# Two-deep ring for the one-hot tiles in the edge-counting phase

A Trainium2 kernel in raw Bass, reviewed for correctness before it was run.

## The reference

~~~python
import numpy as np
import jax
import jax.numpy as jnp
def _softmax(x, axis=-1):
    return jax.nn.softmax(x, axis=axis)
def _gelu(x):
    return jax.nn.gelu(x, approximate=True)
def _silu(x):
    return jax.nn.silu(x)
def _sigmoid(x):
    return jax.nn.sigmoid(x)
def _layernorm(x, axis=-1, eps=1e-05):
    m = jnp.mean(x, axis=axis, keepdims=True)
    v = jnp.var(x, axis=axis, keepdims=True)
    return (x - m) / jnp.sqrt(v + eps)
def _scatter_add(tgt, idx, src, axis=0):
    return tgt.at[idx].add(src)
def _segment_sum(src, seg, n):
    return jax.ops.segment_sum(src, seg, n)
kernel_name = 'mk_gnn_resnorm_d2_gnn_r16_efde8f'
def setup_inputs(seed: int=0):
    np.random.seed(seed)
    _w = jnp.asarray
    def _rec_inputs():
        import jax
        import jax.numpy as jnp
        _gk = jax.random.key(seed)
        x = -6.415e-05 + 1 * jax.random.normal(jax.random.fold_in(_gk, 1), (625, 1024), jnp.float32)
        src = jax.random.randint(jax.random.fold_in(_gk, 2), (20000,), 0, 625, jnp.int32)
        dst = jax.random.randint(jax.random.fold_in(_gk, 3), (20000,), 0, 625, jnp.int32)
        _o = jnp.argsort(dst, stable=True)
        src = src[_o]
        dst = dst[_o]
        edge_type_8 = jax.random.randint(jax.random.fold_in(_gk, 13), (20000,), 0, 8, jnp.int32)
        return (x, src, dst, edge_type_8)
    x, src, dst, edge_type_8 = _rec_inputs()
    def _L0_gnn_setup():
        import jax, jax.numpy as jnp
        import numpy as np
        NEG_SLOPE = 0.1
        EPS = 1e-05
        key = jax.random.key(seed)
        k1, k2, k3, k4, k5 = jax.random.split(key, 5)
        N, E, DIN, DOUT = (625, 10000, 1024, 1024)
        x = jax.random.normal(k1, (N, DIN), dtype=jnp.float32)
        W = jax.random.normal(k2, (DIN, DOUT), dtype=jnp.float32) * 0.02
        a = jax.random.normal(k3, (1, 2 * DOUT), dtype=jnp.float32) * 0.02
        src = jax.random.randint(k4, (E,), 0, N, dtype=jnp.int64)
        dst = jax.random.randint(k5, (E,), 0, N, dtype=jnp.int64)
        return {'x': x, 'W': W, 'a': a, 'src': src, 'dst': dst}
    _L0_gnn_all = _L0_gnn_setup()
    _L0_gnn_in = {k: v for k, v in _L0_gnn_all.items() if k in ('W', 'a')}
    del _L0_gnn_all
    def _L1_gnn_setup():
        import jax, jax.numpy as jnp
        import numpy as np
        N, D, R, E = (625, 1024, 8, 5000)
        def _rgcn(x, edge_index, edge_type, weight, root, bias):
            src, dst = (edge_index[0], edge_index[1])
            msgs = x[src]
            out = x @ root + bias
            n = x.shape[0]
            for r in range(weight.shape[0]):
                mask = (edge_type == r).astype(x.dtype)
                sums = jax.ops.segment_sum(msgs * mask[:, None], dst, num_segments=n)
                cnt = jax.ops.segment_sum(mask, dst, num_segments=n)
                mean = sums / jnp.maximum(cnt, 1.0)[:, None]
                out = out + mean @ weight[r]
            return out
        key = jax.random.key(seed)
        ks = jax.random.split(key, 8)
        s = 1.0 / np.sqrt(D)
        x = jax.random.normal(ks[0], (N, D), dtype=jnp.float32)
        edge_index = jax.random.randint(ks[1], (2, E), 0, N, dtype=jnp.int64)
        edge_type = jax.random.randint(ks[2], (E,), 0, R, dtype=jnp.int64)
        weight = jax.random.normal(ks[3], (R, D, D), dtype=jnp.float32) * s
        root = jax.random.normal(ks[4], (D, D), dtype=jnp.float32) * s
        bias = jnp.zeros((D,), dtype=jnp.float32)
        w_gate = jax.random.normal(ks[5], (2 * D, D), dtype=jnp.float32) * (1.0 / np.sqrt(2 * D))
        b_gate = jnp.zeros((D,), dtype=jnp.float32)
        return {'x': x, 'edge_index': edge_index, 'edge_type': edge_type, 'weight': weight, 'root': root, 'bias': bias, 'w_gate': w_gate, 'b_gate': b_gate}
    _L1_gnn_all = _L1_gnn_setup()
    _L1_gnn_in = {k: v for k, v in _L1_gnn_all.items() if k in ('weight', 'root', 'bias', 'w_gate', 'b_gate')}
    del _L1_gnn_all
    return {'x': x, 'src': src, 'dst': dst, 'edge_type_8': edge_type_8, 'L0_gnn_W': _L0_gnn_in['W'], 'L0_gnn_a': _L0_gnn_in['a'], 'L1_gnn_weight': _L1_gnn_in['weight'], 'L1_gnn_root': _L1_gnn_in['root'], 'L1_gnn_bias': _L1_gnn_in['bias'], 'L1_gnn_w_gate': _L1_gnn_in['w_gate'], 'L1_gnn_b_gate': _L1_gnn_in['b_gate']}
def reference(x, src, dst, edge_type_8, L0_gnn_W, L0_gnn_a, L1_gnn_weight, L1_gnn_root, L1_gnn_bias, L1_gnn_w_gate, L1_gnn_b_gate):
    import jax
    import jax.numpy as jnp
    def _L0_gnn_ref(x, W, a, src, dst):
        import jax, jax.numpy as jnp
        import numpy as np
        NEG_SLOPE = 0.1
        EPS = 1e-05
        N = x.shape[0]
        d = W.shape[1]
        h = x @ W
        a_l, a_r = (a[0, :d], a[0, d:])
        al = h @ a_l
        ar = h @ a_r
        e = jnp.exp(-jax.nn.leaky_relu(al[src] + ar[dst], negative_slope=NEG_SLOPE))
        rowsum = jax.ops.segment_sum(e, src, num_segments=N)
        h_prime = jax.ops.segment_sum(e[:, None] * h[dst], src, num_segments=N)
        h_prime = h_prime / (rowsum[:, None] + EPS)
        return jax.nn.elu(h_prime)
    def _L1_gnn_ref(x, edge_index, edge_type, weight, root, bias, w_gate, b_gate):
        import jax, jax.numpy as jnp
        import numpy as np
        N, D, R, E = (625, 1024, 8, 5000)
        def _rgcn(x, edge_index, edge_type, weight, root, bias):
            src, dst = (edge_index[0], edge_index[1])
            msgs = x[src]
            out = x @ root + bias
            n = x.shape[0]
            for r in range(weight.shape[0]):
                mask = (edge_type == r).astype(x.dtype)
                sums = jax.ops.segment_sum(msgs * mask[:, None], dst, num_segments=n)
                cnt = jax.ops.segment_sum(mask, dst, num_segments=n)
                mean = sums / jnp.maximum(cnt, 1.0)[:, None]
                out = out + mean @ weight[r]
            return out
        u = _rgcn(x, edge_index, edge_type, weight, root, bias)
        z = jnp.concatenate([u, x], axis=1) @ w_gate + b_gate
        h = jnp.tanh(u) * z + x * (1.0 - z)
        return h
    edge_index = jnp.stack([src, dst])
    x = _layernorm(x + _L0_gnn_ref(x, L0_gnn_W, L0_gnn_a, src, dst), axis=-1)
    x = _layernorm(x + _L1_gnn_ref(x, edge_index, edge_type_8, L1_gnn_weight, L1_gnn_root, L1_gnn_bias, L1_gnn_w_gate, L1_gnn_b_gate), axis=-1)
    return x
_drawn_inputs = setup_inputs
def setup_inputs(seed=0):
    import zlib
    import numpy as np
    out = dict(_drawn_inputs(seed))
    spreads = {'L1_gnn_bias': (0.0, 0.1), 'L1_gnn_b_gate': (0.0, 0.1)}
    factors = {}
    for name, (base, spread) in spreads.items():
        noise = np.random.default_rng([zlib.crc32(name.encode()), seed]).standard_normal(out[name].shape)
        drawn = base * np.exp(spread * noise) if base else spread * noise
        out[name] = jnp.asarray(drawn.astype(out[name].dtype))
    for name, factor in factors.items():
        out[name] = (out[name] * factor).astype(out[name].dtype)
    return out
~~~

## The kernel before

This version passed the check below.

Parts that the change does not touch are left out, as marked.

~~~python
import concourse.bass as bass
from concourse import mybir
from contextlib import ExitStack
def gat_rgcn_kernel(nc, dst_cols, src_cols, type_cols, dst_units, xT, x, weights, a, bias, b_gate, counts_dram, out):
    f32 = mybir.dt.float32
    f32r = mybir.dt.float32r
    bf16 = mybir.dt.bfloat16
    f16 = mybir.dt.float16
    i32 = mybir.dt.int32
    i16 = mybir.dt.int16
    ALU = mybir.AluOpType
    ACT = mybir.ActivationFunctionType
    X = mybir.AxisListType.X
    ds = bass.ds
    N, D = x.shape
    P = 128
    KT = D // P
    NT = -(-N // P)
    NP = NT * P
    H2 = D // 2
    R = counts_dram.shape[0]
    EPS = 1e-5
    SLOPE = 0.1
    FLT_MAX = 3.4028234e38
    TILES = dst_cols.shape[1]
    PAIR = 2
    UNITS = dst_units.shape[0]
    WIN = P // R
    WINDOWS = NP // WIN
    HALF_W = WINDOWS // 2
    SUM_W = 5
    SPLIT = 320
    NE = N + N % 2
    NCOL = [(0, SPLIT), (SPLIT, NE - SPLIT)]
    RING = 4
    STEPS = R + 1
    ITEMS = 2 + 2 * KT
    GB = 3
    MEANS = 2 * KT
    def rows(t):
        return P if t < NT - 1 else N - P * (NT - 1)
    ctx = ExitStack()
    with ctx:
        def sem(name):
            return ctx.enter_context(nc.semaphore(name))
        def sb(name, shape, dt, where=ctx):
            return where.enter_context(nc.sbuf_tensor(name, shape, dt))
        M_hi = [sb("M_hi0", [P, KT, NP], f32r)]
        M_lo = [sb("M_lo0", [P, KT, NP], f32r)]
        w_raw = [sb(f"w_raw{b}", [P, H2], f32) for b in range(RING)]
        w_hi = [sb(f"w_hi{b}", [P, H2], f32r) for b in range(RING)]
        w_lo = [sb(f"w_lo{b}", [P, H2], f32r) for b in range(RING)]
        ident = sb("ident", [P, P], f32)
        ones = sb("ones", [P, P], f32)
        ones_r = sb("ones_r", [P, P], f32r)
        eps_col = sb("eps_col", [P, 1], f32)
        alr = sb("alr", [P, 2 * NT], f32)
        rowsum = sb("rowsum", [P, NT], f32)
        mv = sb("mv", [P, NT, 2], f32)
        rstd = sb("rstd", [P, NT], f32)
        stats = sb("stats", [P, 2, 2, 6], f32)
        with ExitStack() as counting:
            sb("under_M_lo1", [P, KT, NP], f32, counting)
            ints = sb("ints", [P, 3, TILES], i32, counting)
            src_f = sb("src_f", [P, TILES], f32, counting)
            q_f = sb("q_f", [P, TILES], f32, counting)
            type_f = sb("type_f", [P, TILES], f32, counting)
            units_i = sb("units_i", [UNITS, PAIR * P], i32, counting)
            unit_mm = sb("unit_mm", [UNITS, 2], f32, counting)
            unit_diag = sb("unit_diag", [UNITS, 2, UNITS + 1], f32, counting)
            iota_up = sb("iota_up", [P, UNITS], f32, counting)
            iota_down = sb("iota_down", [P, UNITS], f32, counting)
            reach = sb("reach", [WINDOWS, 2, UNITS], f32, counting)
            lohi = sb("lohi", [WINDOWS, 4], f32, counting)
            lohi_row = sb("lohi_row", [1, 2 * WINDOWS], i32, counting)
            win_edge = sb("win_edge", [P, 2], f32, counting)
            part_col = sb("part_col", [P, 1], f32, counting)
            win_base = sb("win_base", [P, WINDOWS], f32, counting)
            iota_node = sb("iota_node", [P, NP], f16, counting)
            zeros = sb("zeros", [P, P], bf16, counting)
            iota_i = sb("iota_i", [P, NP], i32, counting)
            hot_src = [sb(f"hot_src{s}", [P, NP], bf16, counting) for s in range(PAIR)]
            hot_q = [sb(f"hot_q{s}", [P, P], bf16, counting) for s in range(PAIR)]
            win_sb = [sb(f"win_sb{b}", [P, NP], f32, counting) for b in range(2)]
        M1 = sb("M1", [P, 2, KT, NP], f32r)
        M_lo.append(M1[:, 0, :, :])
        M_hi.append(M1[:, 1, :, :])
        h_parts = M1[:, :, :, :].rearrange("p s a b -> p s (a b)").rearrange("p s (l t n) -> p (s l) t n", l=2, t=NT)
        def h_part(low, half, t, p=P):
            return h_parts[0:p, ds(2 * half + low, 1), t, :].rearrange("p o n -> p (o n)")
        with ExitStack() as early:
            counts = sb("counts", [P, NT, R, NP], i16, early)
            counts_all = sb("counts_all", [P, NT, NP], f32, early)
            count_f = sb("count_f", [P, NT, SUM_W * WIN], f32, early)
            count_sum = sb("count_sum", [P, NT, SUM_W * WIN], f32, early)
            junk = sb("junk", [P, 2, H2], f32, early)
            dots = sb("dots", [P, 4 * NT], f32, early)
            diag = sb("diag", [P, NT, P], f32, early)
            a_bc = sb("a_bc", [P, 2 * D], f32, early)
            with ExitStack() as first:
                xT_raw = sb("xT_raw", [P, KT, N], f32, first)
            att = sb("att", [P, NT, NP], f32, early)
        with ExitStack() as late:
            x1_hi = sb("x1_hi", [P, NT, D], f32r, late)
            x1_lo = sb("x1_lo", [P, NT, D], f32r, late)
            u = sb("u", [P, NT, D], f32, late)
            bias_bc = sb("bias_bc", [P, D], f32, late)
            bg_bc = sb("bg_bc", [P, D], f32, late)
            with ExitStack() as elu:
                gt = [sb(f"gt{b}", [P, D], f32, elu) for b in range(2)]
                et = [sb(f"et{b}", [P, D], f32, elu) for b in range(2)]
            with ExitStack() as agg:
                C_hi = sb("C_hi", [P, NT, NP], f32r, agg)
                inv = sb("inv", [P, NE], f32, agg)
                mt = [sb(f"mt{b}", [P, SPLIT], f32, agg) for b in range(4)]
                c16 = sb("c16", [P, NT, NP], i16, agg)
            with ExitStack() as final:
                xf = sb("xf", [P, NT, D], f32, final)
                zt = [sb(f"zt{b}", [P, H2], f32, final) for b in range(2)]
        ps = ctx.enter_context(nc.psum_tensor("ps", [P, 8 * H2], f32))
        def bank(b, p=P, c0=0, c=H2):
            return ps[0:p, b * H2 + c0:b * H2 + c0 + c]
        def pair(b, p=P):
            return ps[0:p, 2 * b * H2:2 * (b + 1) * H2]
        edges_here = sem("edges_here")
        xT_here = [sem(f"xT_here{k}") for k in range(KT)]
        a_here = sem("a_here")
        bias_here = sem("bias_here")
        x_here = sem("x_here")
        raw_here = [sem(f"raw_here{b}") for b in range(RING)]
        w_hi_done = sem("w_hi_done")
        w_lo_done = sem("w_lo_done")
        w_used = sem("w_used")
# ... lines 134 to 142 left out
        row_done = sem("row_done")
        built = [sem(f"built{s}") for s in range(PAIR)]
        slot_free = [sem(f"slot_free{s}") for s in range(PAIR)]
        window_counted = sem("window_counted")
        window_copied = sem("window_copied")
# ... lines 148 to 198 left out
        SEG_W = 0
        SEG_U = 2
        SEG_G = SEG_U + 2 * STEPS
        SEGS = SEG_G + 4
        BANKS_G = NT * (SEG_G)
# ... lines 204 to 224 left out
        def _(sp):
            def load_chunk(n, k, at=None, first=False):
                if not first:
                    sp.wait_ge(w_lo_done, 8 * n + k - RING + 1)
                r0, c0 = at or chunk_rows(n, k)
                sp.dma_start(w_raw[k % RING][:, :], weights[ds(r0, P), c0:c0 + H2]).then_inc(raw_here[k % RING], 16)
            def load_ahead(n, last=False):
                for k in range(KT):
# ... lines 233 to 257 left out
            def step_loads(i, last):
# ... lines 259 to 264 left out
                if not last:
                    sp.wait_ge(C_ready, i + 1)
                    sp.dma_start(c16[:, :, :], counts_dram[ds(i + 1, 1), :, :, :].rearrange("o m p n -> p (o m) n"))\
                      .then_inc(c16_here, 16)
            with sp.Fori(0, R // 2 - 1) as j:
# ... lines 270 to 280 left out
        def _(pool):
            steps = [0]
            def step(ins):
                steps[0] += 1
                ins.then_inc(pool_step, 1)
                pool.wait_ge(pool_step, steps[0])
            pool.sem_inc(m_lo_done, 4)
            pool.iota(iota_i[:, :], pattern=[[1, NP]], base=0, channel_multiplier=0).then_inc(pool_consts, 1)
            pool.iota(part_col[:, :], pattern=[[0, 1]], base=0, channel_multiplier=1,
                      allow_small_or_imprecise_dtypes=True).then_inc(pool_consts, 1)
            pool.iota(iota_up[:, :], pattern=[[1, UNITS]], base=1, channel_multiplier=0,
                      allow_small_or_imprecise_dtypes=True).then_inc(pool_consts, 1)
            pool.iota(iota_down[:, :], pattern=[[-1, UNITS]], base=1000, channel_multiplier=0,
                      allow_small_or_imprecise_dtypes=True).then_inc(pool_consts, 1)
            pool.iota(win_base[:, :], pattern=[[P, WINDOWS]], base=0, channel_multiplier=0,
                      allow_small_or_imprecise_dtypes=True).then_inc(pool_consts, 1)
            def split_chunk(n, k):
# ... lines 298 to 306 left out
            def add_relations(half, v):
                pool.wait_ge(turned_read, 2 * (HALF_W * half + v + 1) + 1)
                cols = ds((HALF_W * half + v + 1 - SUM_W) * WIN, SUM_W * WIN)
                n = [(v + 1) // SUM_W * 2 * R - 2 * R]
                def ordered(ins):
# ... lines 312 to 367 left out
        def _(act):
            act.sem_inc(window_copied, 1)
            act.sem_inc(turned_read, 1)
            def split_chunk(n, k, first=False):
                act.wait_ge(raw_here[k % RING], 32 * n + 16 * (k // RING) + 16)
# ... lines 373 to 390 left out
            def place(w, part):
                blocks = [(0, NT - 1), (NT - 1, NT)][part]
                act.wait_ge(turned, 2 * w + part + 1)
                nc.scalar.copy(counts[:, blocks[0]:blocks[1], :, ds(WIN * w, WIN)],
                               bank(7, c=(blocks[1] - blocks[0]) * P).rearrange("p (m d r) -> p m r d", d=WIN, r=R))\
                  .then_inc(turned_read, 1)
            with act.Fori(0, 2) as half:
                for v in range(HALF_W):
                    w = HALF_W * half + v
                    act.wait_ge(window_counted, w + 1)
                    nc.scalar.copy(win_sb[v % 2][:, :].rearrange("p (b n) -> p b n", b=2),
                                   ps[:, 5 * H2:7 * H2].rearrange("p (b n) -> p b n", b=2)[:, :, 0:SPLIT])\
                      .then_inc(window_copied, 1)
                    if v:
# ... lines 405 to 410 left out
                for t in range(NT):
                    act.wait_ge(u_ready, NT * half + t + 1)
                    nc.scalar.copy(h_part(0, half, t, rows(t)), bank(t, rows(t))).then_inc(h_hi_done, 1)
            act.wait_ge(ar_bcast, 1)
            act.wait_ge(diag_done, 1)
            for t in range(NT):
                nc.scalar.activation(att[0:rows(t), t, :].rearrange("p (b n) -> p b n", b=2),
                                     ps[0:rows(t), 5 * H2:7 * H2].rearrange("p (b n) -> p b n", b=2)[:, :, 0:SPLIT],
                                     ACT.Identity, bias=alr[0:rows(t), t:t + 1]).then_inc(sum_done, 1)
            for t in range(NT):
# ... lines 421 to 448 left out
            for half in range(2):
                split_ahead(SEG_U + 2 * R + half)
                for t, kh in [(t, kh) for t in range(NT) for kh in range(2)][half * NT:(half + 1) * NT]:
                    act.wait_ge(xt2_ready, 2 * (2 * t + kh) + 1)
                    nc.scalar.copy(M_hi[1][:, 4 * kh:4 * kh + 4, t * P:t * P + rows(t)],
                                   bank(5 + 2 * (2 * t + kh) % GB).rearrange("p (k n) -> p k n", k=4)[:, :, 0:rows(t)])\
                      .then_inc(xt2_hi_done, 1)
            split_ahead(SEG_G)
            for t in range(NT):
                for kh in range(2):
                    it = 2 * t + kh
                    act.wait_ge(uT_ready, it + 1)
                    nc.scalar.copy(M_hi[0][:, 4 * kh:4 * kh + 4, t * P:t * P + rows(t)],
                                   bank(5 + it % GB).rearrange("p (k n) -> p k n", k=4)[:, :, 0:rows(t)])\
                      .then_inc(uT_hi_done, 1)
            split_ahead(SEG_G + 1)
# ... lines 465 to 473 left out
        def _(dve):
# ... lines 475 to 479 left out
            v = nc.vector
            dve.sem_inc(u_drained, NT)
            dve.sem_inc(g_drained, 3)
            v.memset(ones[:, :], 1.0)
            v.memset(zeros[:, :], 0.0)
            v.memset(ones_r[:, :].bitcast(f32), 1.0)
            v.memset(eps_col[:, :], EPS)
            v.memset(rowsum[:, :], 1.0)
            v.memset(mv[:, :, :], 1.0)
            step(v.memset(dots[:, :], 0.0))
            dve.wait_ge(pool_consts, 5)
            step(v.tensor_copy(iota_node[:, :], iota_i[:, :]))
            step(v.tensor_scalar(ident[:, :], iota_node[:, 0:P], part_col[:, :], None, ALU.is_equal))
            v.tensor_scalar(win_edge[:, 0:1], part_col[:, :], float(WIN), None, ALU.mult)
            step(v.tensor_scalar(win_edge[:, 1:2], part_col[:, :], float(WIN), float(WIN - 1), ALU.mult, ALU.add))
            dve.wait_ge(edges_here, 64)
            v.tensor_reduce(unit_mm[:, 0:1], units_i[:, :], X, ALU.max)
            step(v.tensor_reduce(unit_mm[:, 1:2], units_i[:, :], X, ALU.min))
            for c in range(2):
                d = v.tensor_scalar(unit_diag[:, c, 0:UNITS], ident[0:UNITS, 0:UNITS], unit_mm[:, c:c + 1], None, ALU.mult)
            d.then_inc(units_diag_done, 1)
            v.tensor_copy(src_f[:, :], ints[:, 1, :])
            step(v.tensor_copy(q_f[:, :], ints[:, 0, :]))
            step(v.tensor_copy(type_f[:, :], ints[:, 2, :]))
            step(v.scalar_tensor_tensor(q_f[:, :], q_f[:, :], float(R), type_f[:, :], ALU.mult, ALU.add))
            dve.wait_ge(units_bcast, 1)
            step(v.scalar_tensor_tensor(reach[:, 0, :], ps[0:WINDOWS, 4 * H2:4 * H2 + UNITS], win_edge[0:WINDOWS, 0:1],
                                        iota_down[0:WINDOWS, :], ALU.is_ge, ALU.mult))
            step(v.scalar_tensor_tensor(reach[:, 1, :], ps[0:WINDOWS, 5 * H2:5 * H2 + UNITS], win_edge[0:WINDOWS, 1:2],
                                        iota_up[0:WINDOWS, :], ALU.is_le, ALU.mult))
            step(v.tensor_reduce(lohi[:, 0:2], reach[:, :, :], X, ALU.max))
            step(v.tensor_scalar(lohi[:, 2:3], lohi[:, 0:1], -1.0, 1000.0, ALU.mult, ALU.add))
            v.tensor_scalar(lohi[:, 3:4], lohi[:, 2:3], 1.0, lohi[:, 1:2], ALU.add, ALU.max).then_inc(lohi_done, 1)
            dve.wait_ge(lohi_turned, 1)
            v.tensor_copy(lohi_row[:, 0:WINDOWS], ps[0:1, 6 * H2:6 * H2 + WINDOWS])
            v.tensor_copy(lohi_row[:, WINDOWS:2 * WINDOWS], ps[0:1, 7 * H2:7 * H2 + WINDOWS]).then_inc(row_done, 1)
            dve.wait_ge(row_done, 1)
            turn = dve.alloc_register("dve_turn")
            dve.reg_mov(turn, 0)
            with dve.Fori(0, 2) as half:
                for v_ in range(HALF_W):
                    w = HALF_W * half + v_
                    lo = dve.value_load(lohi_row[0:1, ds(w, 1)], min_val=0, max_val=UNITS - 1)
                    hi = dve.value_load(lohi_row[0:1, ds(w + WINDOWS, 1)], min_val=1, max_val=UNITS)
                    with dve.Fori(lo, hi) as unit:
                        dve.reg_add(turn, turn, 1)
                        n = dve.snap(turn, min_val=1, max_val=WINDOWS * UNITS)
                        for s in range(PAIR):
                            col = ds(unit * PAIR + s, 1)
                            dve.wait_ge(slot_free[s], n)
                            v.tensor_scalar(hot_src[s][:, :], iota_node[:, :], src_f[:, col], None, ALU.is_equal)
                            v.tensor_scalar(hot_q[s][:, :], iota_node[:, 0:P], win_base[:, ds(w, 1)], q_f[:, col],
                                            ALU.add, ALU.is_equal).then_inc(built[s], 1)
                for t in range(NT):
                    r = slice(0, rows(t))
                    dve.wait_ge(h_hi_done, NT * half + t + 1)
                    if t == 0:
                        dve.wait_ge(a_here, 16)
                    for lr in range(2):
                        v.scalar_tensor_tensor(junk[r, lr, :], bank(t, rows(t)), 1.0, a_bc[r, ds(half * H2 + lr * D, H2)],
                                               ALU.mult, ALU.mult, accum_out=dots[r, ds(half * 2 * NT + lr * NT + t, 1)])
                    v.tensor_tensor(h_part(1, half, t, rows(t)), bank(t, rows(t)), h_part(0, half, t, rows(t)).bitcast(f32),
                                    ALU.subtract).then_inc(u_drained, 1)
                    dve.wait_ge(u_drained, NT * half + t + 1 + NT)
            step(v.tensor_tensor(alr[:, :], dots[:, 0:2 * NT], dots[:, 2 * NT:4 * NT], ALU.add))
            for t in range(NT):
                d = v.tensor_scalar(diag[:, t, :], ident[:, :], alr[:, NT + t:NT + t + 1], None, ALU.mult)
            d.then_inc(diag_done, 1)
            for t in range(NT):
                r = slice(0, rows(t))
                dve.wait_ge(sum_done, t + 1)
                v.scalar_tensor_tensor(att[r, t, :], att[r, t, :], SLOPE, att[r, t, :], ALU.mult, ALU.max)\
                    .then_inc(leaky_done, 1)
            dve.wait_ge(summed, 2 * HALF_W // SUM_W * 2 * R)
            for t in range(NT):
                r = slice(0, rows(t))
                dve.wait_ge(exp_done, t + 1)
                v.scalar_tensor_tensor(att[r, t, :], att[r, t, :], FLT_MAX, counts_all[r, t, :], ALU.min, ALU.mult,
                                       accum_out=rowsum[r, t:t + 1]).then_inc(att_done, 1)
            dve.wait_ge(att_done, NT)
            step(v.tensor_scalar(rowsum[:, :], rowsum[:, :], EPS, None, ALU.add))
            step(v.reciprocal(rowsum[:, :], rowsum[:, :]))
            for t in range(NT):
                r = slice(0, rows(t))
                dve.wait_ge(attT_hi_done, t + 1)
                v.tensor_tensor(M_lo[0][r, t, 0:N], pair(t % 3, rows(t))[:, 0:N], M_hi[0][r, t, 0:N].bitcast(f32),
                                ALU.subtract).then_inc(attT_lo_done, 1)
            dve.wait_ge(x_here, 32)
            def elu_start(t):
                r = slice(0, rows(t))
                dve.wait_ge(hp_ready, t + 1)
                v.tensor_scalar(et[t % 2][r, :], pair(t % 3, rows(t)), rowsum[r, t:t + 1], 0.0, ALU.mult, ALU.min)\
                    .then_inc(elu_in, 1)
                v.tensor_scalar(gt[t % 2][r, :], pair(t % 3, rows(t)), rowsum[r, t:t + 1], 0.0, ALU.mult, ALU.max)\
                    .then_inc(hp_read, 1)
            def elu_end(t):
                r = slice(0, rows(t))
                dve.wait_ge(elu_exp, t + 1)
                dve.wait_ge(hp_read, t + 1)
                step(v.scalar_tensor_tensor(gt[t % 2][r, :], et[t % 2][r, :], -1.0, gt[t % 2][r, :], ALU.add, ALU.add))
                step(v.tensor_tensor(u[r, t, :], gt[t % 2][r, :], u[r, t, :], ALU.add))
                for c in range(2):
# ... lines 582 to 609 left out
            def add_u(i, half, t):
                r = slice(0, rows(t))
                dve.wait_ge(u_ready, 2 * NT * i + NT * (SEG_U + half) + t + 1)
                v.tensor_tensor(u[r, t, half * H2:(half + 1) * H2], bank(t, rows(t)), u[r, t, half * H2:(half + 1) * H2],
                                ALU.add).then_inc(u_drained, 1)
            def invert(i, q):
                c0, cn = NCOL[q]
                dve.wait_ge(g_ready, ITEMS * i + q + 1)
                v.tensor_scalar(inv[:, c0:c0 + cn], bank(5 + q, c=cn), 1.0, None, ALU.max).then_inc(g_drained, 1)
                dve.wait_ge(g_drained, ITEMS * i + 3 + q + 1)
                v.reciprocal(inv[:, c0:c0 + cn], inv[:, c0:c0 + cn]).then_inc(inv_ready, 1)
            def scale_mean(i, e):
# ... lines 622 to 626 left out
                dve.wait_ge(m_lo_done, MEANS * i + e + 1)
                v.tensor_tensor(mt[e % 4][:, 0:cn], bank(5 + q % GB, c=cn), inv[:, c0:c0 + cn], ALU.mult)\
                    .then_inc(g_drained, 1)
            def step_work(i):
# ... lines 631 to 635 left out
                        invert(i, 1)
                    for n in range(MEANS // 2):
                        scale_mean(i, half * MEANS // 2 + n)
                        if n < NT - 1:
                            add_u(i, half, n + 1)
            with dve.Fori(0, R // 2) as j:
                for s in range(2):
                    step_work(2 * j + s)
            for half in range(2):
                for t in range(NT):
                    add_u(R, half, t)
                for t, kh in [(t, kh) for t in range(NT) for kh in range(2)][half * NT:(half + 1) * NT]:
                    it = 2 * (2 * t + kh) + 1
                    dve.wait_ge(xt2_ready, it + 1)
                    v.tensor_copy(M_lo[1][:, 4 * kh:4 * kh + 4, t * P:t * P + rows(t)],
                                  bank(5 + it % GB).rearrange("p (k n) -> p k n", k=4)[:, :, 0:rows(t)])\
                        .then_inc(xt2_lo_done, 1)
            for t in range(NT):
                for kh in range(2):
                    it = 2 * t + kh
                    dve.wait_ge(uT_hi_done, it + 1)
                    v.tensor_tensor(M_lo[0][:, 4 * kh:4 * kh + 4, t * P:t * P + rows(t)],
                                    bank(5 + it % GB).rearrange("p (k n) -> p k n", k=4)[:, :, 0:rows(t)],
                                    M_hi[0][:, 4 * kh:4 * kh + 4, t * P:t * P + rows(t)].bitcast(f32), ALU.subtract)\
                        .then_inc(uT_lo_done, 1)
            for half in range(2):
                for t in range(NT):
                    r, c = slice(0, rows(t)), slice(half * H2, (half + 1) * H2)
                    z = zt[t % 2]
                    dve.wait_ge(u_ready, BANKS_G + NT * half + t + 1)
                    v.tensor_tensor(z[r, :], bank(t, rows(t)), bg_bc[r, c], ALU.add).then_inc(u_drained, 1)
                    dve.wait_ge(u_drained, BANKS_G + NT * half + t + 1 + NT)
                    dve.wait_ge(d_done, t + 1)
                    step(v.tensor_tensor(z[r, :], z[r, :], u[r, t, c], ALU.mult))
                    step(v.scalar_tensor_tensor(u[r, t, c], xf[r, t, c], 2.0, z[r, :], ALU.mult, ALU.add))
                    if half:
                        for hh in range(2):
                            s_ = v.bn_stats(stats[r, t % 2, hh, :], u[r, t, hh * H2:(hh + 1) * H2])
                        step(s_)
                        v.bn_aggr(mv[r, t, :], stats[r, t % 2, :, :]).then_inc(var_done, 1)
            for t in range(NT):
                r = slice(0, rows(t))
                dve.wait_ge(std2_done, t + 1)
                step(v.reciprocal(rstd[r, t:t + 1], rstd[r, t:t + 1]))
                v.tensor_scalar(u[r, t, :], u[r, t, :], mv[r, t, 0:1], rstd[r, t:t + 1], ALU.subtract, ALU.mult)\
                    .then_inc(y2_done, 1)
        @block.tensor
        def _(pe):
            mm = nc.tensor.matmul
            for s in range(PAIR):
                pe.sem_inc(slot_free[s], 1)
            pe.wait_ge(units_diag_done, 1)
            for c in range(2):
                last = mm(ps[0:WINDOWS, (4 + c) * H2:(4 + c) * H2 + UNITS], ones[0:UNITS, 0:WINDOWS],
                          unit_diag[:, c, 0:UNITS], start=True, stop=True)
            last.then_inc(units_bcast, 1)
            pe.wait_ge(lohi_done, 1)
            for c in range(2):
                last = mm(ps[0:1, (6 + c) * H2:(6 + c) * H2 + WINDOWS], lohi[:, 2 + c:3 + c],
                          ident[0:WINDOWS, 0:WINDOWS], start=True, stop=True)
            last.then_inc(lohi_turned, 1)
            pe.wait_ge(row_done, 1)
            turn = pe.alloc_register("pe_turn")
            pe.reg_mov(turn, 0)
            def product_item(k, t, lhs_hi, lhs_lo, opens, closes_):
                c = slice(t * P, t * P + rows(t))
                o = bank(t, rows(t))
                mm(o, lhs_hi[:, k, c], w_hi[k % RING][:, :], start=opens, stop=False)
                mm(o, lhs_lo[:, k, c], w_hi[k % RING][:, :], start=False, stop=False)
                last = mm(o, lhs_hi[:, k, c], w_lo[k % RING][:, :], start=False, stop=closes_)
                if closes_:
                    last.then_inc(u_ready, 1)
                elif t == NT - 1:
                    last.then_inc(w_used, 1)
            def turn_back(w, v, part):
                pe.wait_ge(turned_read, 2 * w + part + 1)
                if part == 0:
                    pe.wait_ge(window_copied, w + 2)
                for j, m in enumerate(range(NT - 1) if part == 0 else [NT - 1]):
                    last = nc.tensor.transpose(bank(7, c0=j * P, c=P), win_sb[v % 2][:, m * P:(m + 1) * P], ident[:, :])
                last.then_inc(turned, 1)
            with pe.Fori(0, 2) as half:
                for v in range(HALF_W):
                    w = HALF_W * half + v
                    lo = pe.value_load(lohi_row[0:1, ds(w, 1)], min_val=0, max_val=UNITS - 1)
                    hi = pe.value_load(lohi_row[0:1, ds(w + WINDOWS, 1)], min_val=1, max_val=UNITS)
                    pe.wait_ge(window_copied, w + 1)
                    for c in range(2):
                        mm(bank(5 + c, c=2), zeros[:, :], zeros[:, 0:2], start=True, stop=False, skip_group_check=True)
                    with pe.Fori(lo, hi) as unit:
                        pe.reg_add(turn, turn, 1)
                        n = pe.snap(turn, min_val=1, max_val=WINDOWS * UNITS)
                        for s in range(PAIR):
                            pe.wait_ge(built[s], n)
                            for c in range(2):
                                last = mm(bank(5 + c, c=SPLIT), hot_q[s][:, :], hot_src[s][:, c * SPLIT:(c + 1) * SPLIT],
                                          start=False, stop=False, skip_group_check=True)
                            last.then_inc(slot_free[s], 1)
                    for c in range(2):
                        last = mm(bank(5 + c, c=2), zeros[:, :], zeros[:, 0:2], start=False, stop=True,
                                  skip_group_check=True)
                    last.then_inc(window_counted, 1)
                    if v:
                        turn_back(w - 1, v - 1, 1)
                    for k, t in items(v):
                        if t == 0:
                            pe.wait_ge(w_lo_done, 8 * half + k + 1)
                            pe.wait_ge(xT_lo_done, k + 1)
                        if k == 0:
                            pe.wait_ge(u_drained, NT * half + t + 1)
                        product_item(k, t, M_hi[0], M_lo[0], k == 0, k == KT - 1)
                    turn_back(w, v, 0)
                    if v == HALF_W - 1:
                        turn_back(w, v, 1)
            def product(n, lhs_hi, lhs_lo, before, open_=True, close=True):
                for k in range(KT):
                    pe.wait_ge(w_lo_done, 8 * n + k + 1)
                    for t in range(NT):
                        if k == 0 and open_ and before is not None:
                            pe.wait_ge(u_drained, before + t + 1)
                        product_item(k, t, lhs_hi, lhs_lo, open_ and k == 0, close and k == KT - 1)
            pe.wait_ge(turned_read, 2 * WINDOWS + 1)
            pe.wait_ge(diag_done, 1)
            for c in range(2):
                last = mm(bank(5 + c, c=SPLIT), ones[:, :], diag[:, :, :].rearrange("p a b -> p (a b)")[:, c * SPLIT:(c + 1) * SPLIT],
                          start=True, stop=True)
            last.then_inc(ar_bcast, 1)
            pe.wait_ge(att_done, NT)
            for d in range(NT):
                if d >= 3:
                    pe.wait_ge(attT_lo_done, d - 2)
                for t in range(NT):
                    last = nc.tensor.transpose(pair(d % 3)[:, t * P:t * P + rows(t)], att[0:rows(t), t, d * P:(d + 1) * P],
                                               ident[0:rows(t), 0:rows(t)])
                last.then_inc(attT_ready, 1)
            pe.wait_ge(attT_lo_done, NT)
            for t in range(NT):
                if t >= 3:
                    pe.wait_ge(hp_read, t - 2)
                c = slice(t * P, t * P + rows(t))
                for half in range(2):
                    o = bank(2 * (t % 3) + half, rows(t))
                    for d in range(NT):
                        k = slice(0, rows(d))
                        mm(o, M_hi[0][k, d, c], h_parts[k, 2 * half, d, :], start=d == 0, stop=False)
                        mm(o, M_lo[0][k, d, c], h_parts[k, 2 * half, d, :], start=False, stop=False)
                        last = mm(o, M_hi[0][k, d, c], h_parts[k, 2 * half + 1, d, :], start=False, stop=d == NT - 1)
                last.then_inc(hp_ready, 1)
            for t in range(NT):
# ... lines 785 to 792 left out
            def aggregate(i, half):
                if half == 0:
                    pe.wait_ge(C_ready, i + 1)
                for q in range(0 if half == 0 else 2 + MEANS // 2, 2 + (half + 1) * MEANS // 2):
                    c0, cn = NCOL[q % 2]
                    o = bank(5 + q % GB, c=cn)
                    pe.wait_ge(g_drained, ITEMS * i + q + 1)
                    for m in range(NT):
                        if q < 2:
                            last = mm(o, ones_r[:, :], C_hi[:, m, c0:c0 + cn], start=m == 0, stop=m == NT - 1)
                        else:
                            r, f = slice(0, rows(m)), slice((q - 2) // 2 * P, (q - 2) // 2 * P + P)
                            mm(o, x1_hi[r, m, f], C_hi[r, m, c0:c0 + cn], start=m == 0, stop=False)
                            last = mm(o, x1_lo[r, m, f], C_hi[r, m, c0:c0 + cn], start=False, stop=m == NT - 1)
                    last.then_inc(g_ready, 1)
            def step_work(i, odd):
# ... lines 809 to 816 left out
            for half in range(2):
                n = SEG_U + 2 * R + half
                product(n, M_hi[0], M_lo[0], NT * n)
                for t, kh in [(t, kh) for t in range(NT) for kh in range(2)][half * NT:(half + 1) * NT]:
                    for lo_, src in enumerate((x1_hi, x1_lo)):
# ... lines 822 to 827 left out
                        for k in range(4):
                            f = slice((4 * kh + k) * P, (4 * kh + k + 1) * P)
                            last = nc.tensor.transpose(bank(5 + it % GB, c0=k * P, c=rows(t)),
                                                       src[0:rows(t), t, f].bitcast(f32), ident[0:rows(t), 0:rows(t)])
                        last.then_inc(xt2_ready, 1)
# ... lines 833 to 835 left out
            for t in range(NT):
                for kh in range(2):
# ... lines 838 to 840 left out
                    for k in range(4):
                        last = nc.tensor.transpose(bank(5 + it % GB, c0=k * P, c=rows(t)),
                                                   u[0:rows(t), t, (4 * kh + k) * P:(4 * kh + k + 1) * P],
                                                   ident[0:rows(t), 0:rows(t)])
                    last.then_inc(uT_ready, 1)
            pe.wait_ge(uT_lo_done, 2 * NT)
            product(SEG_G + 1, M_hi[0], M_lo[0], None, open_=False)
            product(SEG_G + 2, M_hi[1], M_lo[1], BANKS_G + NT, close=False)
            product(SEG_G + 3, M_hi[0], M_lo[0], None, open_=False)
def kernel(**inputs):
    import numpy as np
# ... lines 852 to 880 left out
    args = [nc.dram_tensor(name, v.shape, mybir.dt.from_np(v.dtype), kind="ExternalInput").ap() for name, v in arrays.items()]
    counts = nc.dram_tensor("counts_dram", (relations, -(-n // 128), 128, 128 * -(-n // 128)), mybir.dt.int16, kind="Internal").ap()
    out = nc.dram_tensor("out", (n, d), mybir.dt.float32, kind="ExternalOutput").ap()
# ... lines 884 to 886 left out
~~~

## The change

The change lets the Vector engine build the one-hot tiles of the next turn while the Tensor engine still multiplies those of the current turn. Each of the two one-hot operands of a pair gets `DEPTH` slots in one tensor, picked at run time by `n % DEPTH`. `slot_free` starts at `DEPTH` rather than 1, so the builder may run up to two turns ahead. The aim is to keep the Vector engine busy while the Tensor engine is occupied with the interleaved products and transposes.

~~~diff
--- before.py
+++ after.py
@@ -22,8 +22,9 @@
     EPS = 1e-5
     SLOPE = 0.1
     FLT_MAX = 3.4028234e38
     TILES = dst_cols.shape[1]
+    DEPTH = 2
     PAIR = 2
     UNITS = dst_units.shape[0]
     WIN = P // R
     WINDOWS = NP // WIN
@@ -78,10 +79,10 @@
             win_base = sb("win_base", [P, WINDOWS], f32, counting)
             iota_node = sb("iota_node", [P, NP], f16, counting)
             zeros = sb("zeros", [P, P], bf16, counting)
             iota_i = sb("iota_i", [P, NP], i32, counting)
-            hot_src = [sb(f"hot_src{s}", [P, NP], bf16, counting) for s in range(PAIR)]
-            hot_q = [sb(f"hot_q{s}", [P, P], bf16, counting) for s in range(PAIR)]
+            hot_src = sb("hot_src", [P, PAIR, DEPTH * NP], bf16, counting)
+            hot_q = sb("hot_q", [P, PAIR, DEPTH * P], bf16, counting)
             win_sb = [sb(f"win_sb{b}", [P, NP], f32, counting) for b in range(2)]
         M1 = sb("M1", [P, 2, KT, NP], f32r)
         M_lo.append(M1[:, 0, :, :])
         M_hi.append(M1[:, 1, :, :])
@@ -526,10 +527,10 @@
                         n = dve.snap(turn, min_val=1, max_val=WINDOWS * UNITS)
                         for s in range(PAIR):
                             col = ds(unit * PAIR + s, 1)
                             dve.wait_ge(slot_free[s], n)
-                            v.tensor_scalar(hot_src[s][:, :], iota_node[:, :], src_f[:, col], None, ALU.is_equal)
-                            v.tensor_scalar(hot_q[s][:, :], iota_node[:, 0:P], win_base[:, ds(w, 1)], q_f[:, col],
+                            v.tensor_scalar(hot_src[:, s, ds((n % DEPTH) * NP, NP)], iota_node[:, :], src_f[:, col], None, ALU.is_equal)
+                            v.tensor_scalar(hot_q[:, s, ds((n % DEPTH) * P, P)], iota_node[:, 0:P], win_base[:, ds(w, 1)], q_f[:, col],
                                             ALU.add, ALU.is_equal).then_inc(built[s], 1)
                 for t in range(NT):
                     r = slice(0, rows(t))
                     dve.wait_ge(h_hi_done, NT * half + t + 1)
@@ -682,9 +683,9 @@
         @block.tensor
         def _(pe):
             mm = nc.tensor.matmul
             for s in range(PAIR):
-                pe.sem_inc(slot_free[s], 1)
+                pe.sem_inc(slot_free[s], DEPTH)
             pe.wait_ge(units_diag_done, 1)
             for c in range(2):
                 last = mm(ps[0:WINDOWS, (4 + c) * H2:(4 + c) * H2 + UNITS], ones[0:UNITS, 0:WINDOWS],
                           unit_diag[:, c, 0:UNITS], start=True, stop=True)
@@ -727,9 +728,10 @@
                         n = pe.snap(turn, min_val=1, max_val=WINDOWS * UNITS)
                         for s in range(PAIR):
                             pe.wait_ge(built[s], n)
                             for c in range(2):
-                                last = mm(bank(5 + c, c=SPLIT), hot_q[s][:, :], hot_src[s][:, c * SPLIT:(c + 1) * SPLIT],
+                                last = mm(bank(5 + c, c=SPLIT), hot_q[:, s, ds((n % DEPTH) * P, P)],
+                                          hot_src[:, s, ds((n % DEPTH) * NP + c * SPLIT, SPLIT)],
                                           start=False, stop=False, skip_group_check=True)
                             last.then_inc(slot_free[s], 1)
                     for c in range(2):
                         last = mm(bank(5 + c, c=2), zeros[:, :], zeros[:, 0:2], start=False, stop=True,
~~~

## The check

The check is the build for the chip, then a run in the instruction-level simulator with its race detector on. The run must end, and the outputs must be finite and agree with the reference within bounds. The ways it can end:

A. it passes
B. a data race: two accesses to the same memory (SBUF, PSUM or DRAM) that nothing orders, a PSUM bank conflict among them
C. a semaphore race: a wait that different increments can meet, or an increment or clear that is not ordered with a wait and can change what the wait sees
D. deadlock or hang: instructions wait on each other for ever, whether the build finds the cycle, the simulator stops, or the run times out
E. NaN or inf turns up in an output or on the way
F. wrong values: finite, but they differ from the reference by more than the check allows
G. a read of memory that was never written or still holds another tile's data, or an access out of bounds
H. the build refuses the kernel: no space, an operand or instruction that the hardware rules do not allow, or a check of the builder such as low-precision accumulation
I. the chip stops the program with an error

## The review, before the run

**Ring handshake, safe.** At turn n the builder waits `slot_free[s] >= n`. The count is 2 plus the finished PE turns, so turn n-2 is done, and that turn was the last user of slot `n % 2`. PE waits `built[s] >= n`, which the second build instruction raises. The first build stands before it on the same engine, as in the passing version. `turn` starts at 0 on both engines and runs over the same `lo`/`hi`, so the parities agree. Each semaphore is raised by one engine only.

**Indices, safe.** The largest offset in `hot_src` is 640 + 320 + 320 = 1280 = `DEPTH * NP`; in `hot_q` it is 128 + 128 = 256. The partition stays dim 0 and the inner step is 1. Some build risk remains in `%` on a snapped value and in register offsets on matmul operands.

**SBUF overlay, least trusted.** `counting` closes before `M1` is allocated, so `M1` takes the same addresses; the name `under_M_lo1` says so. `M1` is 2·8·640·4 = 40960 bytes per partition, and `counts`, the first `early` tensor, starts right behind it. `counts` is live during counting. Everything in `counting` must therefore end within 40960 bytes.

20000 edges give 158 tiles and 79 units. The tensors, in bytes per partition:
- `under_M_lo1`: 20480.
- `ints` 1896; `src_f`, `q_f`, `type_f` 3·632; `units_i` 1024; `unit_mm` 8; `unit_diag` 640.
- the two iotas 632; `reach` 632; `lohi` 16; `lohi_row` 320; `win_edge` and `part_col` 12; `win_base` 160.
- `iota_node` 1280; `zeros` 256; `iota_i` 2560. The sum after `under_M_lo1` is 11332.
- Before: `hot_src` 2560, `hot_q` 512, `win_sb` 5120. The sum is 19524 of 20480, so it fits with 956 to spare, padding aside.
- After: `hot_src` 5120, `hot_q` 1024, `win_sb` 5120. The sum is 22596, which is 2116 bytes too many. Small alignment padding only adds to this.

`win_sb[1]` is last, so, padding aside, its elements from about 111 onward lie on the first 2116 bytes of `counts`. That is block 0, all of relation 0, and relation 1 up to about node 418.

**Consequences.** ACT fills `win_sb[v % 2]` on every odd window and overwrites counts that `place` already stored. The fp32 bits of 1.0 read as int16 give 0 and 16256. In the other direction, `place(w, 0)` can spoil columns that `turn_back(w, v, 1)` still has to read.

**What orders the overlap.**
- ACT's window copies, its `place` writes and PE's transposes are chained through `turned`, `turned_read`, `window_copied` and `window_counted`. Those pairs are ordered, but the data is wrong.
- GpSimd's `add_relations` reads `counts` after `pool.wait_ge(turned_read, ...)`. ACT's later copy into `win_sb[1]` waits only for `window_counted`, with no wait for those reads.
- Example: the sum of windows 0-4 starts after `place(4, 1)`, during window 5. Window 7 then writes `win_sb[1]` over the same bytes.
- An indirect chain runs from a later GpSimd weight split through `w_lo_done` to PE. PE needs chunk 3 only after it has counted window 7. The `RING` of four and the look-ahead loads suggest that chunk 2 was split well before the sum. That program order is in omitted lines, so an accidental ordering is possible; the data would then still be wrong.

**Other overlays, safe.** `h_part(0, 1, t)` covers only tensors before `hot_src`, whose addresses did not move. `h_part(1, 1, t)` is written after `h_hi_done`, when counting is over. Total SBUF peak does not grow, because `M1` plus `early` is larger than `counting`.

**Numerics of the ring, safe.** The one-hot values and the accumulation order are the same as before.

Chances: A 5%, B 62%, C 1%, D 2%, E 2%, F 20%, G 2%, H 5%, I 1%.

Forecast: B

## The result

The version failed with a data race.

~~~text
RaceCondition: Single-core race (core 0)
WRITE(win_sb1) without proper synchronization with prior op WRITE(counts) which is Activation instruction #14, but this WRITE is only synchronized with Activation instructions through #13.
Prior Instruction I-1665 : ACT TensorCopy out=[dt.int16@counts_set:R[Activation_tmp_1670][[25600, 128], [640, 32], [1, 16]]] in=[dt.float32@ps_set+3584:[[4096, 128], [128, 4], [1, 8], [8, 16]]]  update:S[turned_read]++1
Current Instruction I-1675 : ACT TensorCopy wait:S[window_counted]>=R[Activation_tmp_1672] out=[dt.float32@win_sb1_set:[[640, 128], [1, 640]]] in=[dt.float32@ps_set+2560:[[4096, 128], [512, 2], [1, 320]]]  update:S[window_copied]++1
~~~

## The repair

A later version passed the same check. Against the failing version:

~~~diff
--- before.py
+++ after.py
@@ -17,19 +17,19 @@
     KT = D // P
     NT = -(-N // P)
     NP = NT * P
     H2 = D // 2
     R = counts_dram.shape[0]
     EPS = 1e-5
     SLOPE = 0.1
     FLT_MAX = 3.4028234e38
     TILES = dst_cols.shape[1]
-    DEPTH = 2
+    DEPTH = 3
     PAIR = 2
     UNITS = dst_units.shape[0]
     WIN = P // R
     WINDOWS = NP // WIN
     HALF_W = WINDOWS // 2
     SUM_W = 5
     SPLIT = 320
     NE = N + N % 2
     NCOL = [(0, SPLIT), (SPLIT, NE - SPLIT)]
@@ -56,53 +56,55 @@
         ones_r = sb("ones_r", [P, P], f32r)
         eps_col = sb("eps_col", [P, 1], f32)
         alr = sb("alr", [P, 2 * NT], f32)
         rowsum = sb("rowsum", [P, NT], f32)
         mv = sb("mv", [P, NT, 2], f32)
         rstd = sb("rstd", [P, NT], f32)
         stats = sb("stats", [P, 2, 2, 6], f32)
         with ExitStack() as counting:
             sb("under_M_lo1", [P, KT, NP], f32, counting)
-            ints = sb("ints", [P, 3, TILES], i32, counting)
             src_f = sb("src_f", [P, TILES], f32, counting)
             q_f = sb("q_f", [P, TILES], f32, counting)
-            type_f = sb("type_f", [P, TILES], f32, counting)
-            units_i = sb("units_i", [UNITS, PAIR * P], i32, counting)
-            unit_mm = sb("unit_mm", [UNITS, 2], f32, counting)
-            unit_diag = sb("unit_diag", [UNITS, 2, UNITS + 1], f32, counting)
-            iota_up = sb("iota_up", [P, UNITS], f32, counting)
-            iota_down = sb("iota_down", [P, UNITS], f32, counting)
-            reach = sb("reach", [WINDOWS, 2, UNITS], f32, counting)
-            lohi = sb("lohi", [WINDOWS, 4], f32, counting)
             lohi_row = sb("lohi_row", [1, 2 * WINDOWS], i32, counting)
-            win_edge = sb("win_edge", [P, 2], f32, counting)
-            part_col = sb("part_col", [P, 1], f32, counting)
             win_base = sb("win_base", [P, WINDOWS], f32, counting)
             iota_node = sb("iota_node", [P, NP], f16, counting)
             zeros = sb("zeros", [P, P], bf16, counting)
-            iota_i = sb("iota_i", [P, NP], i32, counting)
             hot_src = sb("hot_src", [P, PAIR, DEPTH * NP], bf16, counting)
             hot_q = sb("hot_q", [P, PAIR, DEPTH * P], bf16, counting)
+            with ExitStack() as setup:
+                ints = sb("ints", [P, 3, TILES], i32, setup)
+                iota_i = sb("iota_i", [P, NP], i32, setup)
+                part_col = sb("part_col", [P, 1], f32, setup)
+                win_edge = sb("win_edge", [P, 2], f32, setup)
+                lohi = sb("lohi", [WINDOWS, 4], f32, setup)
             win_sb = [sb(f"win_sb{b}", [P, NP], f32, counting) for b in range(2)]
         M1 = sb("M1", [P, 2, KT, NP], f32r)
         M_lo.append(M1[:, 0, :, :])
         M_hi.append(M1[:, 1, :, :])
         h_parts = M1[:, :, :, :].rearrange("p s a b -> p s (a b)").rearrange("p s (l t n) -> p (s l) t n", l=2, t=NT)
         def h_part(low, half, t, p=P):
             return h_parts[0:p, ds(2 * half + low, 1), t, :].rearrange("p o n -> p (o n)")
         with ExitStack() as early:
             counts = sb("counts", [P, NT, R, NP], i16, early)
             counts_all = sb("counts_all", [P, NT, NP], f32, early)
             count_f = sb("count_f", [P, NT, SUM_W * WIN], f32, early)
             count_sum = sb("count_sum", [P, NT, SUM_W * WIN], f32, early)
+            with ExitStack() as setup:
+                type_f = sb("type_f", [P, TILES], f32, setup)
+                units_i = sb("units_i", [UNITS, PAIR * P], i32, setup)
+                unit_mm = sb("unit_mm", [UNITS, 2], f32, setup)
+                unit_diag = sb("unit_diag", [UNITS, 2, UNITS + 1], f32, setup)
+                iota_up = sb("iota_up", [P, UNITS], f32, setup)
+                iota_down = sb("iota_down", [P, UNITS], f32, setup)
+                reach = sb("reach", [WINDOWS, 2, UNITS], f32, setup)
+            diag = sb("diag", [P, NT, P], f32, early)
             junk = sb("junk", [P, 2, H2], f32, early)
             dots = sb("dots", [P, 4 * NT], f32, early)
-            diag = sb("diag", [P, NT, P], f32, early)
             a_bc = sb("a_bc", [P, 2 * D], f32, early)
             with ExitStack() as first:
                 xT_raw = sb("xT_raw", [P, KT, N], f32, first)
             att = sb("att", [P, NT, NP], f32, early)
         with ExitStack() as late:
             x1_hi = sb("x1_hi", [P, NT, D], f32r, late)
             x1_lo = sb("x1_lo", [P, NT, D], f32r, late)
             u = sb("u", [P, NT, D], f32, late)
             bias_bc = sb("bias_bc", [P, D], f32, late)
~~~

## Which parts matter

Each of these was run through the same check:

- only the part of the repair at lines 26 to 26 (from `DEPTH = 2`) of the failing version: read memory that it had not written, or went out of bounds ("RuntimeError: Attempt to read data for sbuf tensor hot_q (id: 49) accessed memory that's potentially conflicting with /   - counts (line 48, ")
- only the part of the repair at lines 82 to 85 (from `iota_i = sb("iota_i", [P, NP], i32, counting)`) of the failing version: was refused by the build ("ValueError: Tensor name 'ints' already used (TensorDebugInfo(tensor_name='ints', format='NHC', shape=VecI64([128, 3, 158]))) /   line 891, in kernel: gat_rgcn_kernel(nc, *args, counts, out) /   line 85, in gat_rgcn_kernel: ints = sb("ints", [P, 3, TILES], i32, setup)")
- only the part of the repair at lines 97 to 99 (from `junk = sb("junk", [P, 2, H2], f32, early)`) of the failing version: was refused by the build ("ValueError: Tensor name 'type_f' already used (TensorDebugInfo(tensor_name='type_f', format='NC', shape=VecI64([128, 158]))) /   line 894, in kernel: gat_rgcn_kernel(nc, *args, counts, out) /   line 98, in gat_rgcn_kernel: type_f = sb("type_f", [P, TILES], f32, setup)")
- the repair without its part at lines 26 to 26 (from `DEPTH = 2`) of the failing version: passed the check
- the repair without its part at lines 65 to 78 (from `ints = sb("ints", [P, 3, TILES], i32, counting)`) of the failing version: was refused by the build ("ValueError: Tensor name 'ints' already used (TensorDebugInfo(tensor_name='ints', format='NHC', shape=VecI64([128, 3, 158]))) /   line 899, in kernel: gat_rgcn_kernel(nc, *args, counts, out) /   line 85, in gat_rgcn_kernel: ints = sb("ints", [P, 3, TILES], i32, setup)")

## Why

The fault is a placement of memory. `counting` closes before `M1` is allocated, so `M1` reuses its addresses, and `counts` stands right behind `M1`. `M1` holds 2·8·640·4 = 40960 bytes per partition. Everything in `counting` must end within that, or it lies on `counts`, which is in use during the counting.

With `TILES` = 158 (the build messages print `VecI64([128, 158])`) and 79 units, the tensors after `under_M_lo1` may take 20480 bytes. Before the change they took 19524. The lines
`hot_src = sb("hot_src", [P, PAIR, DEPTH * NP], bf16, counting)` and
`hot_q = sb("hot_q", [P, PAIR, DEPTH * P], bf16, counting)`
add 2560 and 512 bytes, which makes 22596. `win_sb` is last, so, padding aside, `win_sb1` runs from 20036 to 22596, and its last 2116 bytes are the first 2116 bytes of `counts`: relation 0 of block 0 and part of relation 1.

The run with `DEPTH = 3` alone agrees with this sum. There, padding aside, `hot_src` ends at 19012 and `hot_q` at 20548, 68 bytes too far, and the tool names `hot_q` against `counts`.

The message follows from the waits. Take the copy of window w into `win_sb1`; it waits `window_counted >= w + 1`.
- In code order the Tensor engine first runs `turn_back(w - 1, ..., 0)`. It waits `turned_read >= 2w - 1`; with the initial 1, that covers every `place` through (w-2, 1). It also waits `window_copied >= w + 1`, which covers the copy of window w-1.
- Then it counts window w and raises `window_counted`.
- Only after that comes `turn_back(w - 1, v - 1, 1)`, the first wait for `place(w - 1, 0)`, at `turned_read >= 2w`.

So when the copy starts, one earlier ScalarE write to `counts` is left unproven by these waits: `place(w - 1, 0)`. The tool says the same: synchronized through #13, not with #14. The 32 in its output pattern is four blocks times eight relations, which is part 0. The wait structure was harmless while the two tensors shared no byte.

**The repair.** It changes no wait, and of the increments just the start value of `slot_free`, which follows `DEPTH`; it shortens `counting`. `ints`, `iota_i`, `part_col`, `win_edge` and `lohi` go into a `setup` scope that ends before `win_sb`, so `win_sb` reuses their bytes. They are last read before `row_done`, ahead of any window copy. The other setup tensors go under `early`, beneath `diag` and `junk`. With `DEPTH = 2`, `win_sb1` then ends, padding aside, at 14544 of 20480; with 3, at 17616. This is a cure: the shared bytes are gone.

`DEPTH = 3` has no part in it. The repair without it passed, and it alone failed another way. By the sums, the move under `win_sb` alone saves 4484 bytes and ends at 18112, enough for `DEPTH = 2` (not run). `DEPTH = 3` would end at 21184, so it needs the move under `early` too.

The evidence does not settle which move alone suffices, since each version run with just part of the moves was refused over duplicate tensor names. Nor does it settle whether moving `diag` ahead of `junk` is needed, or whether other pairs also raced.

## On a chip

Yes. By the code's addresses, a window copy into `win_sb1` overwrites counts that `place` has stored, and it does so even if ScalarE executes its instructions in order, so edge counts of block 0 would be spoiled. This rests on the code's arithmetic and on the tool naming the two tensors; no chip run is shown, nor how far the output would be off.

## The review in hindsight

The deciding step was the byte sum: 22596 against 20480, with `win_sb[1]` on the start of `counts`. The letter and the cause were both right.

The pair was not. The review wrote of window copies, `place` writes and transposes: "Those pairs are ordered, but the data is wrong." The reported race is exactly such a pair, `place` against the next window copy, both on ScalarE. The step assumed that a chain of four semaphores covers every pair, and did not count which increment each wait proves. `last.then_inc(window_counted, 1)` stands in code before `turn_back(w - 1, v - 1, 1)`, and that call holds the Tensor engine's first wait on the increment of `place(w - 1, 0)`. Reading those two printed lines in order, with the waits inside `turn_back`, would have shown the gap.

The pair that the review did put forward, GpSimd's reads in `add_relations` against the copy, is neither confirmed nor refuted. The 20% it gave to wrong values rested partly on the ordering it had wrongly granted.

## What to carry to other kernels

When a buffer grows inside a scope whose addresses are used again, sum the scope's bytes against the tensor that replaces it, and look at what lives just past the end. Here a change whose semaphores were right failed only on 2116 bytes, padding aside. To judge whether two accesses are ordered, count which increment each wait proves, also for two instructions of one engine. Waits that served disjoint buffers may not order buffers that have come to overlap.
